# A change to a kernel

A Trainium2 kernel in raw Bass. Each change is traced through the code before it is run; then its result is given, and at the end why.

## The inputs

From the reference program:

~~~python
kernel_name = 'mk_decoder_preln_d2_seqx_r8_2d64e8'
~~~

The reference program's inputs, by name, type and shape:

~~~text
x: float32 [32, 64, 128]
ctx_512: float32 [32, 64, 64]
itok_BxS2xS_0_7: int32 [32, 64, 64]
L0_attn_wq: float32 [128, 128]
L0_attn_bq: float32 [128]
L0_attn_wk: float32 [128, 128]
L0_attn_bk: float32 [128]
L0_attn_wv: float32 [128, 128]
L0_attn_bv: float32 [128]
L0_attn_wo: float32 [128, 128]
L0_attn_bo: float32 [128]
L0_xattn_Wq: float32 [128, 1024]
L0_xattn_Wk: float32 [64, 1024]
L0_xattn_Wv: float32 [64, 1024]
L0_xattn_Wo: float32 [1024, 128]
L0_xattn_bo: float32 [128]
L0_ffn_W1: float32 [128, 32]
L0_ffn_b1: float32 [32]
L0_ffn_W2: float32 [32, 8]
L0_ffn_b2: float32 [8]
L0_ffn_Wa: float32 [8, 128, 512]
L0_ffn_Wb: float32 [8, 512, 128]
L1_attn_Wq: float32 [128, 128]
L1_attn_Wk: float32 [128, 128]
L1_attn_Wv: float32 [128, 128]
L1_attn_Wo: float32 [128, 128]
L1_attn_norm_w: float32 [16]
L1_xattn_proj_in: float32 [8, 256, 128]
L1_xattn_proj_out: float32 [8, 128, 256]
L1_ffn_Wr: float32 [128, 16]
L1_ffn_br: float32 [16]
L1_ffn_W1: float32 [16, 128, 512]
L1_ffn_W3: float32 [16, 128, 512]
L1_ffn_W2: float32 [16, 512, 128]
L1_ffn_gamma: float32 [16, 128]
L1_ffn_beta: float32 [16, 128]
~~~

## The kernel

This version passes the check below. Parts that the changes do not touch are left out, as marked.

~~~python
from contextlib import ExitStack
import numpy as np
import concourse.bass as bass
from concourse import mybir
from concourse.alu_op_type import AluOpType as ALU
ACT = mybir.ActivationFunctionType
AX = mybir.AxisListType
F32 = mybir.dt.float32
I32 = mybir.dt.int32
U32 = mybir.dt.uint32
F32R = mybir.dt.float32r
B, S, D = 32, 64, 128
P = 128
T = B * S // P
EPS = 1e-5
H0, DH0 = 16, 8
HX, DX = 16, 64
CD = 64
JX = HX * CD // P
E0, F0, K0, R0 = 8, 512, 3, 32
H1, D1 = 8, 16
EX, FX = 8, 256
E1, F1, K1 = 16, 512, 2
SLOTS = (K1 * B * S + E1 * (P - 1)) // P
CAP = T * P
SPARE_ROW = E1 * CAP
IDLE = K1 * B * S
CONST_WIDTHS = [P, P + H0, H1, P, P, E1, SLOTS, E1, K1 * T, 1]
G = 4
# ... lines 30 to 35 stand in the diff
ZHALVES = 2 * ZSLOTS
C0, CX, C1 = F0 // P, FX // P, F1 // P
ZONE_LAG, ENS_LAG = 5, 9
ZONE_PART, ENS_PART = E0 * F0 // T, EX * FX // T
class Tally:
    def __init__(self, sem, unit=1):
        self.sem, self.unit, self.n = sem, unit, 0
    def on(self, instruction):
        instruction.then_inc(self.sem, self.unit)
        self.n += self.unit
        return self.n
class NormSemaphores:
    def __init__(self, sem, name):
        self.moments, self.root, self.normed = sem(f"{name}_moments"), sem(f"{name}_root"), sem(f"{name}_normed")
        self.turned, self.moved = sem(f"{name}_turned"), sem(f"{name}_moved")
class Norm:
    def __init__(self, sems, base, buffers, turn, h_of, hT_of, rounds=False):
        self.h, self.stat, self.mv, self.ve, self.rstd = buffers
        self.turn, self.h_of, self.hT_of, self.rounds = turn, h_of, hT_of, rounds
        self.moments, self.root = sems.moments, sems.root
        self.normed, self.turned, self.moved, self.base = sems.normed, sems.turned, sems.moved, base
def build(nc, a, out):
    a = dict(a)
    a["routed_rows"] = nc.dram_tensor("routed_rows", (SPARE_ROW + P, D + 1), F32, kind="Internal").ap()
    a["answers"] = nc.dram_tensor("answers", (IDLE + SLOTS * P, D), F32, kind="Internal").ap()
    ctx = ExitStack()
    with ctx:
        def sem(name):
            return ctx.enter_context(nc.semaphore(name))
        def sb(name, shape, dt=F32, at=None):
            return (at or ctx).enter_context(nc.sbuf_tensor(name, shape, dt))
        def twice(name, shape, dt=F32, at=None):
            return [sb(f"{name}{u}", shape, dt, at) for u in range(2)]
        def row(src, parts=P):
            return src.rearrange("(o n) -> o n", o=1).to_broadcast([parts, src.shape[0]])
        PE, DVE, ACTE, POOL, SP = nc.tensor, nc.vector, nc.scalar, nc.gpsimd, nc.sync
        banks = ctx.enter_context(nc.psum_tensor("banks", [P, 8, 512], F32))
        bank = [banks[:, k, :] for k in range(8)]
        X = sb("X", [P, T, D])
# ... lines 75 to 78 left out
        ident, same_head0, head_of1, causal, before, ids, slot_start, first_rows, places_of, idle_place = (
            consts[:, c:c + w] for c, w in zip(cut, CONST_WIDTHS))
# ... lines 81 to 91 left out
        wpi, wpo = sb("wpi", [P, EX, FX]), sb("wpo", [P, EX, CX, D])
# ... lines 93 to 96 left out
        picked, gate = sb("picked", [P, G, S]), sb("gate", [P, T, EX])
# ... lines 98 to 128 left out
        zslot_w = sb("zslot_w", [P, ZSLOTS], at=w3)
        zx = twice("zx", [P, 2, P], at=w3)
        zhid, zhidT = twice("zhid", [P, F0], at=w3), twice("zhidT", [P, C0, P], at=w3)
        zy, YT = twice("zy", [P, D], at=w3), sb("YT", [P, B * S], at=w3)
        w3.close()
        wz.close()
        w13 = sb("w13", [P, 2, E1 * F1])
        wpi_high, wpi_low = sb("wpi_high", [P, EX, FX]), sb("wpi_low", [P, EX, FX])
        rows = twice("rows", [P, G, K1, D + 1])
        lg, both = sb("lg", [P, G, E1]), sb("both", [P, G, E1])
        hots = [sb(f"hot{k}", [P, G, E1]) for k in range(K1)]
        earlier = sb("earlier", [P, G + 1, E1])
        rk = sb("rk", [P, K1, G])
        best8, best8_at, best8_f = sb("best8", [P, T, 8]), sb("best8_at", [P, G, 8], U32), sb("best8_f", [P, K1, G])
        row_at = sb("row_at", [P, K1, G], U32)
        place = sb("place", [P, G, E1])
        shares = sb("shares", [P, K1, T])
        next_row = sb("next_row", [P, E1])
        ones = sb("ones", [P, P])
        stat4, mv4, ve4, rstd4 = sb("stat4", [P, G, 6]), sb("mv4", [P, G, 2]), sb("ve4", [P, G]), sb("rstd4", [P, G])
        taken8, taken_step = sb("taken8", [1, E1 + 1]), sb("taken_step", [1, E1])
        hT4 = chosen[:].rearrange("p t s -> p (t s)")[:, 0:G * P].bitcast(F32).rearrange("p (t n) -> p t n", t=G)
        size, end, gap, size_i = sb("size", [1, E1]), sb("end", [1, E1]), sb("gap", [1, E1]), sb("size_i", [1, E1], I32)
        slot_ef = sb("slot_ef", [1, SLOTS])
        slot_e, slot_g, slot_row = (sb(n, [1, SLOTS], U32) for n in ("slot_e", "slot_g", "slot_row"))
        w4 = ExitStack()
        kT, qT = twice("kT", [P, P], at=w4), twice("qT", [P, P], at=w4)
        v1 = [sb(f"v1_{u}", [P, H1, 2 * D1], at=w4) for u in range(3)]
        in_hid = [t[:].rearrange("p c n -> p (c n)") for t in ghid]
        q4 = [t[:, 8 * P:12 * P].rearrange("p (s i) -> p s i", s=4) for t in in_hid]
        sm = [t[:, 12 * P:16 * P].rearrange("p (h i) -> p h i", h=H1) for t in in_hid]
        in_weight = weight[:].rearrange("p t k -> p (t k)")
        in_chosen = chosen[:].rearrange("p t k -> p (t k)").bitcast(F32)
# ... lines 162 to 167 stand in the diff
        eps_col = o_tok[0][:, S + 16:S + 17]
        w4.close()
        w6 = ExitStack()
        xg, yn = twice("xg", [P, D + 1], at=w6), [sb(f"yn{u}", [P, D], at=w6) for u in range(ANSWERS)]
        places, answer_at = sb("places", [P, SLOTS], at=w6), [sb(f"answer_at{u}", [P, 1], U32, at=w6) for u in range(ANSWERS)]
        aside, gb = twice("aside", [P, 1], at=w6), twice("gb", [P, 2 * D], at=w6)
        w6.close()
        silu = [t[:, 0, :] for t in ghid]
        prodT = [t[:, 1, :].rearrange("p (c n) -> p c n", n=P) for t in ghid]
        got = w13[:].rearrange("p k f -> p (k f)")[:, 0:T * K1 * D].rearrange("p (t k d) -> p t k d", k=K1, d=D)
        pe_end, dve_end, act_end, pool_end = sem("pe_end"), sem("dve_end"), sem("act_end"), sem("pool_end")
        first_ld, cx_ld, r_ld = Tally(sem("first_loaded"), 16), Tally(sem("cross_weights_loaded"), 16), Tally(sem("router_loaded"), 16)
        a_ld, t_ld = Tally(sem("causal_weights_loaded"), 16), Tally(sem("router1_loaded"), 16)
        zones_ld, ens_ld = Tally(sem("zone_weights_loaded"), 16), Tally(sem("ensemble_weights_loaded"), 16)
        experts_ld, narrow_ld = Tally(sem("expert_weights_loaded"), 16), Tally(sem("expert_second_weights_loaded"), 16)
        g_ld = Tally(sem("gates_loaded"), 16)
        out_st, padded = Tally(sem("stored"), 16), Tally(sem("rows_padded"), 16)
        filled = Tally(sem("filled"))
        folded, fold_moved_v, fold_moved_a = sem("folded"), sem("fold_moved_by_vector"), sem("fold_moved_by_scalar")
        stream_norms, store_norms = NormSemaphores(sem, "stream_norm"), NormSemaphores(sem, "store_norm")
        n0 = Norm(stream_norms, 0, norm_sets[0], bank[0][:, 0:P], lambda n: norm_sets[0][0][n % 2][:], lambda n: hT[n % 2][:])
        n0_added = sem("n0_added")
        q_made, kv_made, parts_made, biased = (sem(n) for n in ("q_made", "kv_made", "map_parts_made", "kv_biased"))
        mapped, sums_made, sums_masked, applied, divided0 = (sem(n) for n in ("mapped", "sums_made", "sums_masked", "applied", "divided0"))
        o_turned0, o_moved0, projected0, streamed0 = (sem(n) for n in ("o_turned0", "o_moved0", "projected0", "streamed0"))
        nx = Norm(stream_norms, T, norm_sets[0], bank[6][:, 0:P], lambda n: norm_sets[0][0][n % 2][:], lambda n: hT[n % 2][:])
        nz = Norm(store_norms, 0, norm_sets[1], bank[6][:, P:2 * P], lambda n: norm_sets[1][0][n % 2][:], lambda n: HT[:, n, :], rounds=True)
        nx_added, nz_added, nz_lowered, nz_pooled = sem("nx_added"), sem("nz_added"), sem("nz_lowered"), sem("nz_pooled")
        keys_in, vals_in = [sem(f"keys_in{u}") for u in range(2)], [sem(f"vals_in{u}") for u in range(2)]
        queried, q_moved, scored, shifted, raised = (sem(n) for n in ("queried", "q_moved", "scored", "shifted", "raised"))
        summed, shared, p_turned, p_moved = (sem(n) for n in ("summed", "shared", "p_turned", "p_moved"))
        mixed, mix_moved, projectedx, streamedx = (sem(n) for n in ("mixed", "mix_moved", "projectedx", "streamedx"))
        wza_rounded, wza_lowered = sem("wza_rounded"), sem("wza_lowered")
        z_step, z_raised, z_hid, z_logits = Tally(sem("zone_step")), sem("zone_raised"), sem("zone_hid"), sem("zone_logits")
        z_tanh, pad_made, z_ranked, z_listed = sem("zone_tanh"), sem("pad_made"), sem("zone_ranked"), sem("zone_slots_listed")
        z_picked, z_widened, z_gated, z_turned, z_moved = (sem(n) for n in ("z_picked", "z_widened", "z_gated", "z_turned", "z_moved"))
        z_narrowed, z_weighed, z_y_turned, z_added = (sem(n) for n in ("z_narrowed", "z_weighed", "z_y_turned", "z_added"))
        z_back, z_streamed = sem("z_back"), sem("z_streamed")
        gate_step = sem("gate_step")
        n1 = Norm(stream_norms, 2 * T, norm_sets[0], bank[3][:, 3 * P:4 * P], lambda n: norm_sets[0][0][n % 2][:], lambda n: hT[n % 2][:])
        ne = Norm(store_norms, T, norm_sets[1], bank[7][:, 0:P], lambda n: norm_sets[1][0][n % 2][:], lambda n: HT[:, n, :], rounds=True)
        ne_lowered = sem("ne_lowered")
        wo1_scaled = sem("wo1_scaled")
        causal_made, qkv_made, qkv_moved, spread, scored1, masked = (sem(n) for n in (
            "causal_made", "qkv_made", "qkv_moved", "spread", "scored1", "masked"))
        mixed1, taken1, squared1, summed1, rooted1, root_spread = (sem(n) for n in (
# ... lines 214 to 220 stand in the diff
        rows_in, affine_in = [sem(f"rows_in{u}") for u in range(2)], [sem(f"affine_in{u}") for u in range(2)]
        answered = [sem(f"answered{u}") for u in range(ANSWERS)]
        x_turned, x_moved, noted, addressed = (sem(n) for n in ("x_turned", "x_moved", "noted", "addressed"))
        gate_up, value_up, gated, product = (sem(n) for n in ("gate_up", "value_up", "gated", "product"))
        h_turned, h_moved, narrowed1 = sem("h_turned"), sem("h_moved"), sem("narrowed1")
        y_moments, y_root, y_centred, y_done = (sem(n) for n in ("y_moments", "y_root", "y_centred", "y_done"))
        arrived = [Tally(sem(f"answers_loaded{i}"), 16) for i in range(PIECES)]
        added = sem("added")
        def run(step, n, count=T):
            if 0 <= n < count:
                step(n)
        def ends(engine, k):
            engine.wait_ge(pe_end, k)
            engine.wait_ge(dve_end, k)
            engine.wait_ge(act_end, k)
            engine.wait_ge(pool_end, k)
        def norm_moments(z, n):
            if n > 1:
                DVE.wait_ge(z.normed, z.base + n - 1)
                DVE.wait_ge(z.moments, 3 * (z.base + n - 1))
            DVE.bn_stats(z.stat[n % 2][:], X[:, n, :]).then_inc(z.moments, 1)
        def norm_gather(z, n):
            DVE.wait_ge(z.moments, 3 * (z.base + n) + 1)
            if n > 1:
                DVE.wait_ge(z.normed, z.base + n - 1)
            DVE.bn_aggr(z.mv[n % 2][:], z.stat[n % 2][:]).then_inc(z.moments, 1)
        def norm_invert(z, n):
            DVE.wait_ge(z.moments, 3 * (z.base + n) + 2)
            if n > 1:
                DVE.wait_ge(z.root, z.base + n - 1)
            DVE.tensor_scalar(z.ve[n % 2][:], z.mv[n % 2][:, 1:2], EPS, None, ALU.add).then_inc(z.moments, 1)
        def norm_root(z, n):
            POOL.wait_ge(z.moments, 3 * (z.base + n + 1))
# ... lines 254 to 256 left out
        def norm_apply(z, n):
# ... lines 258 to 261 left out
            DVE.tensor_scalar(z.h_of(n), X[:, n, :], z.mv[n % 2][:, 0:1], z.rstd[n % 2][:, 0:1],
# ... lines 263 to 268 left out
        def norm_move(z, n):
            ACTE.wait_ge(z.turned, z.base + n + 1)
            dst = z.hT_of(n)
            ACTE.activation(dst.bitcast(F32R) if z.rounds else dst, z.turn, ACT.Copy).then_inc(z.moved, 1)
        zeroed = 4
        def sync_first():
            first_ld.on(SP.dma_start(X[:], a["x"].rearrange("b s d -> (b s) d").rearrange("(t p) d -> p t d", p=P)))
# ... lines 276 to 407 left out
        def lin_stream(n):
            DVE.wait_ge(projected0, n + 1)
            DVE.wait_ge(n0_added, n + 1)
            DVE.tensor_tensor(X[:, n, :], X[:, n, :], bank[6][:, 0:P], ALU.add).then_inc(streamed0, 1)
# ... lines 412 to 435 left out
        def lin_turn_move(n):
# ... lines 437 to 439 left out
            ACTE.activation(oT[n % 2][:], bank[5][:, 0:P], ACT.Copy).then_inc(o_moved0, 1)
# ... lines 441 to 459 left out
        def lin_add(n):
            POOL.wait_ge(n0.normed, n0.base + n + 1)
            POOL.tensor_tensor(X[:, n, :], X[:, n, :], bo0[:], ALU.add).then_inc(n0_added, 1)
# ... lines 463 to 483 left out
        def scalar_fold():
            ends(ACTE, 1)
            ACTE.wait_ge(folded, JX)
            for k in range(2):
                ACTE.activation(wvo[:, 4 * k:4 * k + 4, :], bank[2 + k][:].rearrange("p (j n) -> p j n", j=4), ACT.Copy).then_inc(fold_moved_a, 1)
# ... lines 489 to 556 left out
        def cross_shift(n):
            u = n % 2
            for k in range(2):
# ... lines 560 to 564 left out
                DVE.tensor_reduce(top[u][:, heads], s, AX.X, ALU.max).then_inc(shifted, 1)
# ... lines 566 to 568 left out
        def cross_share(n):
            u = n % 2
            for k in range(2):
# ... lines 572 to 575 left out
                DVE.tensor_reduce(tot[u][:, heads], pr[u][:, heads, :], AX.X, ALU.add).then_inc(summed, 1)
                DVE.wait_ge(summed, 4 * n + 2 * k + 1)
                DVE.reciprocal(tot[u][:, heads], tot[u][:, heads]).then_inc(summed, 1)
        def cross_stream(n):
            DVE.wait_ge(projectedx, n + 1)
            DVE.wait_ge(nx_added, n + 1)
            DVE.tensor_tensor(X[:, n, :], X[:, n, :], bank[7][:, 0:D], ALU.add).then_inc(streamedx, 1)
# ... lines 583 to 593 left out
        def zone_lower(n):
            DVE.wait_ge(nz.moved, nz.base + n + 1)
            DVE.tensor_tensor(HT_low[:, n, :].bitcast(F32R), nz.turn, HT[:, n, :], ALU.subtract).then_inc(nz_lowered, 1)
            DVE.tensor_reduce(pooled[:, 2 * n:2 * n + 2], nz.turn.rearrange("p (b n) -> p b n", b=2), AX.X, ALU.add).then_inc(nz_pooled, 1)
# ... lines 598 to 622 left out
        def cross_raise(n):
            for k in range(2):
                heads = slice(8 * k, 8 * k + 8)
                ACTE.wait_ge(shifted, 4 * n + 2 * k + 2)
                ACTE.activation(pr[n % 2][:, heads, :], pr[n % 2][:, heads, :], ACT.Exp, scale=DX ** -0.5).then_inc(raised, 1)
        def cross_turn_move(n):
            for k in range(2):
# ... lines 630 to 632 left out
                ACTE.activation(prT[n % 2][:, 4 * k:4 * k + 4, :], bank[4 + k][:].rearrange("p (j n) -> p j n", j=4),
                                ACT.Copy).then_inc(p_moved, 1)
        def cross_mix_move(n):
            for b in range(2):
# ... lines 637 to 639 left out
                ACTE.activation(ov[n % 2][:, :, b * S:(b + 1) * S], bank[4 + b][:].rearrange("p (j n) -> p j n", j=JX),
                                ACT.Copy).then_inc(mix_moved, 1)
        def cross_query_move(n):
            for k in range(2):
# ... lines 644 to 646 left out
                ACTE.activation(qx[n % 2][:, 4 * k:4 * k + 4, :], bank[k][:].rearrange("p (j n) -> p j n", j=4),
                                ACT.Copy).then_inc(q_moved, 1)
# ... lines 649 to 658 left out
        def cross_add(n):
            POOL.wait_ge(nx.normed, nx.base + n + 1)
            POOL.tensor_tensor(X[:, n, :], X[:, n, :], box[:], ALU.add).then_inc(nx_added, 1)
        def zone_add(n):
            POOL.wait_ge(nz.normed, nz.base + n + 1)
            POOL.tensor_tensor(X[:, n, :], X[:, n, :], norm_sets[1][0][n % 2][:], ALU.add).then_inc(nz_added, 1)
# ... lines 665 to 761 left out
        def tensor_zones():
# ... lines 763 to 774 left out
            for g in range(GROUPS):
# ... lines 776 to 786 left out
        def zone_move(n):
# ... lines 788 to 790 left out
            ACTE.activation(zhidT[n % 2][:], bank[2 + n % 2][:].rearrange("p (c n) -> p c n", c=C0), ACT.Copy).then_inc(z_moved, 1)
        def zone_weigh(n):
# ... lines 793 to 795 left out
            ACTE.activation(zy[n % 2][:], bank[4 + n % 2][:, 0:D], ACT.Copy, scale=zslot_w[:, n:n + 1]).then_inc(z_weighed, 1)
        def scalar_zones():
# ... lines 798 to 800 left out
            ACTE.activation(rh[:], bank[6][0:R0, 0:B], ACT.Tanh, bias=rb1[:, 0:1], scale=1.0 / S).then_inc(z_tanh, 1)
# ... lines 802 to 811 left out
        def vector_zone_routes():
# ... lines 813 to 834 left out
            z.on(DVE.tensor_reduce(both0[:], hots0[:].rearrange("b k e -> b e k"), AX.X, ALU.add))
# ... lines 836 to 854 left out
            z.on(DVE.tensor_reduce(half_at[:], hots0[:], AX.X, ALU.add))
            DVE.wait_ge(z_raised, 1)
            z.on(DVE.tensor_reduce(one[:], best[:, first3], AX.X, ALU.add))
# ... lines 858 to 877 left out
        def gate_make(g, e, n):
# ... lines 879 to 884 left out
            DVE.tensor_reduce(gate[:, tiles, e:e + 1], picked[:], AX.X, ALU.add).then_inc(gate_step, 1)
        def vector_zones():
# ... lines 887 to 890 left out
            gates = [(g, e) for g in range(GROUPS) for e in range(E0)]
# ... lines 892 to 898 left out
            for g in range(GROUPS):
                tiles = slice(g * G, (g + 1) * G)
                DVE.wait_ge(z_back, g + 1)
                DVE.tensor_tensor(X[:, tiles, :], X[:, tiles, :], bank[g][:].rearrange("p (t d) -> p t d", t=G), ALU.add).then_inc(z_streamed, 1)
# ... lines 903 to 931 left out
        ups, narrows = banks[:, 0:2, :], bank[2]
# ... lines 933 to 937 left out
        TICKS = ENS_FROM + GROUPS * EX + 1
# ... lines 939 to 951 left out
        def expert_at(tick, step):
            n = tick - ENS_FROM
            if 0 <= n < GROUPS * EX:
                step(n // EX, n % EX, n)
# ... lines 956 to 977 left out
        def causal_mix(n):
            PE.wait_ge(masked, n + 1)
            for r in range(2):
                for q in range(4):
                    for b in range(2):
                        h = 2 * q + r
                        m = PE.matmul(mixes1[32 * q:32 * q + 32, b, chunk(r)], v1[n % 3][chunk(b), h, :], sm[n % 2][chunk(b), h, :],
                                      start=True, stop=True)
            m.then_inc(mixed1, 1)
        def causal_sum(n):
            PE.wait_ge(squared1, 2 * n + 2)
            if n > 0:
                PE.wait_ge(divided1, n)
            if n > 1:
                PE.wait_ge(streamed1, n - 1)
            for r in range(2):
                m = PE.matmul(sums1[:, 4 * r:4 * r + 4], sq1[n % 2][:, r].rearrange("p b i -> p (b i)"), pair_mean, start=True, stop=True)
            m.then_inc(summed1, 1)
        def causal_spread_root(n):
            PE.wait_ge(inverted1, n + 1)
            if n > 0:
                PE.wait_ge(streamed1, n)
            for r in range(2):
                for q in range(4):
                    m = PE.matmul(spread1[32 * q:32 * q + 32, r * P:(r + 1) * P], rt1[n % 2][:, 4 * r + q:4 * r + q + 1].to_broadcast([P, 32]),
                                  ident, start=True, stop=True)
            m.then_inc(root_spread, 1)
        def causal_out(n):
            PE.wait_ge(divided1, n + 1)
            PE.wait_ge(rooted1, min(n + 2, T))
            for r in range(2):
                m = PE.matmul(out1, on1[n % 2][:, r].rearrange("p b i -> p (b i)"), wo1[:, r, :], start=(r == 0), stop=(r == 1))
            m.then_inc(projected1, 1)
# ... lines 1011 to 1017 stand in the diff
                    PE.wait_ge(r_step.sem, r_at[g - 1, "chosen"])
                elif g > 1:
                    PE.wait_ge(r_step.sem, r_at[g - 2, "placed"])
            if n > 0:
                PE.wait_ge(ne_lowered, n)
            norm_turn(ne, n)
        def ens_widen(g, e, n):
            if e == 0:
                PE.wait_ge(ne.moved, ne.base + G * (g + 1))
                PE.wait_ge(ne_lowered, G * (g + 1))
            if n == 0:
                PE.wait_ge(wpi_lowered, T)
            for c in range(CX):
                if n > 0:
                    PE.wait_ge(e_raised, CX * (n - 1) + c + 1)
                f, tiles = slice(c * P, (c + 1) * P), slice(g * G, (g + 1) * G)
                PE.matmul(ups[:, c, :], wpi_high[:, e, f].bitcast(F32R), HT[:, tiles, :].bitcast(F32R), start=True, stop=False)
                PE.matmul(ups[:, c, :], wpi_low[:, e, f].bitcast(F32R), HT[:, tiles, :].bitcast(F32R), start=False, stop=False)
                PE.matmul(ups[:, c, :], wpi_high[:, e, f].bitcast(F32R), HT_low[:, tiles, :].bitcast(F32R), start=False, stop=True).then_inc(e_widened, 1)
# ... lines 1037 to 1043 stand in the diff
                                  start=(c == 0), stop=(c == CX - 1))
            m.then_inc(e_narrowed, 1)
        def route_turn(g, half, tick):
            if g > 0:
                PE.wait_ge(r_scored, g)
            if g < 2:
                PE.wait_ge(ne_lowered, through(tick))
                if g > 0:
                    PE.wait_ge(r_step.sem, r_at[g - 1, "placed"])
                if half:
                    PE.wait_ge(r_moved, 2 * g + half)
            else:
                PE.wait_ge(streamed1, T)
            for t in (2 * half, 2 * half + 1) if g < 2 else range(G):
                PE.wait_ge(r_step.sem, r_at[g, "normed"] - G + 1 + t)
                m = PE.transpose(turns_of(g, t), rows[g % 2][:, t, 0, 0:D], ident)
            m.then_inc(r_turned, 1)
        def route_score(g, tick):
            PE.wait_ge(ne_lowered, through(tick))
            PE.wait_ge(r_moved, moves_of[g] + (2 if g < 2 else 1))
            if g > 0:
                PE.wait_ge(r_step.sem, r_at[g - 1, "placed"])
            for t in range(G):
                m = PE.matmul(logits[:, t, :], hT4[:, t, :], wr[:], start=True, stop=True)
            m.then_inc(r_scored, 1)
        def route_rank(g, tick):
            PE.wait_ge(ne_lowered, through(tick))
            PE.wait_ge(r_step.sem, r_at[g, "chosen"])
            PE.matmul(flat(counts), ones[:], flat(earlier[:]), start=True, stop=False)
            PE.matmul(flat(ranks), before, flat(both[:]), start=False, stop=True).then_inc(r_ranked, 1)
        def tensor_layer():
            ends(PE, 4)
            PE.wait_ge(a_ld.sem, a_ld.n)
            PE.wait_ge(filled.sem, filled.n)
# ... lines 1078 to 1082 left out
            for k in range(TICKS):
                g, e = divmod(k - ENS_FROM, EX)
                middle, last = 0 < g < GROUPS - 1, g == GROUPS - 1
# ... lines 1086 to 1090 left out
                expert_at(k, ens_widen)
# ... lines 1092 to 1094 left out
                expert_at(k - 1, ens_narrow)
# ... lines 1096 to 1100 left out
                tile_at(k, ENS_LAG, ens_turn)
                if middle and e == 4:
                    route_score(g - 1, k)
                if middle and e == 6 or last and e == 4:
                    route_rank(g - 1, k)
        def ens_moments(n):
            DVE.wait_ge(streamed1, n + 1)
            norm_moments(ne, n)
            norm_gather(ne, n)
            norm_invert(ne, n)
        def causal_moments(n):
            norm_moments(n1, n)
            norm_gather(n1, n)
            norm_invert(n1, n)
        def causal_mask(n):
            DVE.wait_ge(scored1, n + 1)
            if n > 1:
                DVE.wait_ge(mixed1, n - 1)
            DVE.tensor_tensor(sm[n % 2].rearrange("p (g s) i -> p g s i", g=2), scores1.rearrange("p g (s i) -> p g s i", s=4),
                              causal_half.unsqueeze(1).unsqueeze(1).to_broadcast([P, 2, 4, S]), ALU.mult).then_inc(masked, 1)
        def causal_invert(n):
            DVE.wait_ge(rooted1, n + 1)
            DVE.reciprocal(rt1[n % 2], rt1[n % 2]).then_inc(inverted1, 1)
        def causal_divide(n):
            DVE.wait_ge(root_spread, n + 1)
            DVE.wait_ge(taken1, n + 1)
            if n > 1:
                DVE.wait_ge(projected1, n - 1)
            DVE.tensor_tensor(on1[n % 2].rearrange("p r b i -> p (r b i)"), o1[n % 2].rearrange("p r b i -> p (r b i)"), spread1,
                              ALU.mult).then_inc(divided1, 1)
        def causal_stream(n):
            DVE.wait_ge(projected1, n + 1)
            DVE.tensor_tensor(X[:, n, :], X[:, n, :], out1, ALU.add).then_inc(streamed1, 1)
        def ens_lower(n):
# ... lines 1135 to 1151 stand in the diff
                z.on(DVE.bn_stats(stat4[:, t, :], X[:, g * G + t, :]))
            for t in range(G):
                DVE.wait_ge(z.sem, z.n - G + 1)
                z.on(DVE.bn_aggr(mv4[:, t, :], stat4[:, t, :]))
            DVE.wait_ge(z.sem, z.n)
            z.on(DVE.tensor_scalar(ve4[:], mv4[:, :, 1], EPS, None, ALU.add))
            r_at[g, "moments"] = z.n
        def route_apply(g):
            z = r_step
            if g > 1:
                DVE.wait_ge(rows_sent, (g - 1) * K1 * G * 16)
                DVE.wait_ge(r_copied, g - 1)
            DVE.wait_ge(r_rooted, g + 1)
            for t in range(G):
                z.on(DVE.tensor_scalar(rows[g % 2][:, t, 0, 0:D], X[:, g * G + t, :], mv4[:, t, 0:1], rstd4[:, t:t + 1],
                                       ALU.subtract, ALU.mult))
            r_at[g, "normed"] = z.n
            z.on(DVE.tensor_copy(rows[g % 2][:, :, :, D], places_of.rearrange("p (t k) -> p t k", k=K1)[:, g * G:(g + 1) * G, :]))
        def route_choose(g):
            z = r_step
            DVE.wait_ge(r_scored, g + 1)
            DVE.wait_ge(z.sem, z.n)
            z.on(DVE.tensor_tensor(lg[:], logits, over_e(br[:]), ALU.add))
            DVE.wait_ge(z.sem, z.n)
            for t in range(G):
                z.on(DVE.max(best8[:, g * G + t, :], lg[:, t, :]))
            for t in range(G):
                DVE.wait_ge(z.sem, z.n - G + 1)
                z.on(DVE.max_index(best8_at[:, t, :], best8[:, g * G + t, :], lg[:, t, :]))
            DVE.wait_ge(z.sem, z.n)
            z.on(DVE.tensor_copy(best8_f[:], best8_at[:, :, 0:K1].rearrange("p t k -> p k t")))
            DVE.wait_ge(z.sem, z.n)
            for k in range(K1):
                z.on(DVE.tensor_tensor(hots[k][:], over_e(ids), best8_f[:, k, :].unsqueeze(2).to_broadcast([P, G, E1]), ALU.is_equal))
# ... lines 1186 to 1191 left out
        def route_place(g):
# ... lines 1193 to 1199 left out
            for k in range(K1):
                DVE.wait_ge(z.sem, z.n - K1 + 1)
                z.on(DVE.tensor_reduce(rk[:, k, :], hots[k][:], AX.X, ALU.add))
# ... lines 1203 to 1208 left out
        def vector_slots(first, count):
# ... lines 1210 to 1233 left out
            z.on(DVE.tensor_reduce(slot_ef[:, 0:count], past, AX.X, ALU.add))
# ... lines 1235 to 1239 left out
            z.on(DVE.tensor_reduce(slot_ef[:, 0:count], past, AX.X, ALU.add))
# ... lines 1241 to 1257 left out
        def vector_layer():
# ... lines 1259 to 1270 left out
            for k in range(TICKS):
                g, e = divmod(k - ENS_FROM, EX)
                middle, last = 0 < g < GROUPS - 1, g == GROUPS - 1
# ... lines 1274 to 1285 left out
                expert_at(k - 1, ens_stream)
# ... lines 1287 to 1299 left out
        def causal_project_move(n):
            u = n % 2
            ACTE.wait_ge(qkv_made, n + 1)
            if n > 1:
                ACTE.wait_ge(spread, n - 1)
                ACTE.wait_ge(scored1, n - 1)
            ACTE.activation(qT[u][:], bank[3][:, 0:P], ACT.Copy).then_inc(qkv_moved, 1)
            ACTE.activation(kT[u][:], bank[3][:, P:2 * P], ACT.Copy).then_inc(qkv_moved, 1)
            if n > 2:
                ACTE.wait_ge(mixed1, n - 2)
            ACTE.activation(v1[n % 3][:, :, 0:D1], bank[3][:, 2 * P:3 * P].rearrange("p (h d) -> p h d", h=H1), ACT.Copy).then_inc(qkv_moved, 1)
        def causal_square(n):
            ACTE.wait_ge(mixed1, n + 1)
            if n > 1:
                ACTE.wait_ge(summed1, n - 1)
                ACTE.wait_ge(divided1, n - 1)
            ACTE.activation(o1[n % 2].rearrange("p r b i -> p b r i"), mixes1.rearrange("p b (r i) -> p b r i", r=2), ACT.Copy).then_inc(taken1, 1)
            ACTE.wait_ge(taken1, n + 1)
            ACTE.activation(sq1[n % 2].rearrange("p r b i -> p (r b i)"), o1[n % 2].rearrange("p r b i -> p (r b i)"), ACT.Square).then_inc(squared1, 1)
            ACTE.wait_ge(squared1, 2 * n + 1)
            flat_sq = sq1[n % 2].rearrange("p r b i -> p (r b i)")
            ACTE.activation(flat_sq, flat_sq, ACT.Relu, bias=is_sum[:, 2:3]).then_inc(squared1, 1)
        def causal_root(n):
            ACTE.wait_ge(summed1, n + 1)
            if n > 1:
                ACTE.wait_ge(root_spread, n - 1)
            ACTE.activation(rt1[n % 2], sums1, ACT.Sqrt, scale=EPS, bias=eps_col).then_inc(rooted1, 1)
        wpi_f, wpi_hf, wpi_lf = (w[:].rearrange("p e f -> p (e f)") for w in (wpi, wpi_high, wpi_low))
        def ens_round(n):
            part = slice(n * ENS_PART, (n + 1) * ENS_PART)
            ACTE.activation(wpi_hf[:, part].bitcast(F32R), wpi_f[:, part], ACT.Copy).then_inc(wpi_rounded, 1)
        def ens_raise(g, e, n):
            for c in range(CX):
                ACTE.wait_ge(e_widened, CX * n + c + 1)
# ... lines 1334 to 1339 stand in the diff
                ACTE.wait_ge(r_scored, g)
            tiles = slice(2 * half, 2 * half + 2) if g < 2 else slice(0, G)
            turned = bank[7][:, P:3 * P] if g < 2 else bank[6]
            ACTE.activation(hT4[:, tiles, :], turned.rearrange("p (t n) -> p t n", n=P), ACT.Copy).then_inc(r_moved, 1)
        def route_copy(g):
            ACTE.wait_ge(r_step.sem, r_at[g, "normed"])
            if g > 1:
                ACTE.wait_ge(rows_sent, (g - 1) * K1 * G * 16)
            ACTE.activation(rows[g % 2][:, :, 1, 0:D], rows[g % 2][:, :, 0, 0:D], ACT.Copy).then_inc(r_copied, 1)
        def scalar_layer():
            ends(ACTE, 4)
            ACTE.preload_act_table(ACT.Sqrt)
            ACTE.wait_ge(a_ld.sem, a_ld.n)
            ACTE.wait_ge(filled.sem, filled.n)
            ACTE.wait_ge(ens_ld.sem, ens_ld.n)
            ACTE.wait_ge(causal_made, 9)
            for k in range(TICKS):
                g, e = divmod(k - ENS_FROM, EX)
                middle, last = 0 < g < GROUPS - 1, g == GROUPS - 1
                tile_at(k, 2, causal_project_move)
                run(ens_round, k)
                expert_at(k, ens_raise)
                tile_at(k, 4, causal_square)
                tile_at(k, 5, causal_root)
                tile_at(k, 1, causal_norm_move)
                if middle and e in (2, 3):
                    route_move(g - 1, e - 2)
                if last and e == 1:
                    route_move(g - 1)
# ... lines 1369 to 1374 stand in the diff
            POOL.wait_ge(qkv_moved, 3 * n + 1)
            if n > 1:
                POOL.wait_ge(scored1, n - 1)
            POOL.tensor_tensor(q4[u], qT[u][:].unsqueeze(1).to_broadcast([P, 4, P]),
                               quarter_of.unsqueeze(2).to_broadcast([P, 4, P]), ALU.mult).then_inc(spread, 1)
        def ens_remainder(n):
# ... lines 1381 to 1386 stand in the diff
                POOL.wait_ge(r_step.sem, r_at[g - 1, "normed"])
            POOL.tensor_tensor(rstd4[:], ve4[:], neghalf[:, 0:G], ALU.pow).then_inc(r_rooted, 1)
        def route_send(g, tiles=range(G)):
            POOL.wait_ge(r_step.sem, r_at[g, "placed"] - 1)
            POOL.wait_ge(r_copied, g + 1)
            for t in tiles:
                for k in range(K1):
                    POOL.indirect_dma_start(a["routed_rows"], bass.IndirectOffsetOnAxis(ap=row_at[:, k, t:t + 1], axis=0),
                                            rows[g % 2][:, t, k, :], None).then_inc(rows_sent, 16)
        def pool_causal_tables():
            h = head_of1.rearrange("p (q r) -> p r q", r=2)
            POOL.tensor_tensor(causal_half, causal[:, 0:S], causal[:, S:P], ALU.add).then_inc(causal_made, 1)
            POOL.tensor_tensor(quarter_of, head_of1[:, 0:4], head_of1[:, 4:8], ALU.add).then_inc(causal_made, 1)
            POOL.tensor_tensor(pairs_of, h[:, 0, :], h[:, 1, :], ALU.add).then_inc(causal_made, 1)
            POOL.tensor_tensor(is_sum[:, 1:3], h[:, 1, 0:2], h[:, 1, 2:4], ALU.add).then_inc(causal_made, 1)
            POOL.wait_ge(causal_made, 4)
            POOL.tensor_tensor(is_sum[:, 0:1], is_sum[:, 1:2], is_sum[:, 2:3], ALU.add).then_inc(causal_made, 1)
            POOL.wait_ge(causal_made, 5)
            POOL.tensor_scalar(is_sum[:, 3:4], is_sum[:, 0:1], 1.0 / D1 - 1.0 / D1 / EPS, 1.0 / D1 / EPS, ALU.mult, ALU.add).then_inc(causal_made, 1)
            POOL.tensor_scalar(is_sum[:, 2:3], is_sum[:, 0:1], -1.0, None, ALU.mult).then_inc(causal_made, 1)
            POOL.tensor_scalar(eps_col, neghalf[:, 0:1], -2.0 * EPS, None, ALU.mult).then_inc(causal_made, 1)
            POOL.wait_ge(causal_made, 6)
            POOL.tensor_tensor(pair_mean, pairs_of, is_sum[:, 3:4].to_broadcast([P, 4]), ALU.mult).then_inc(causal_made, 1)
        def pool_values():
            ends(POOL, 4)
            for v in v1:
                filled.on(POOL.memset(v[:], 1.0))
        def pool_layer():
            POOL.wait_ge(ens_ld.sem, ens_ld.n)
            POOL.wait_ge(padded.sem, padded.n)
            for k in range(TICKS):
                g, e = divmod(k - ENS_FROM, EX)
                tile_at(k, 0, lambda n: norm_root(n1, n))
# ... lines 1420 to 1425 stand in the diff
                    route_send(g - 2, (e,))
                if g == GROUPS - 1 and e == 5:
                    route_send(g - 1)
        def number_of(engine, table, n, last):
            return engine.value_load(table[0:1, n:n + 1], min_val=0, max_val=last)
        def expert_of(engine, kind, n):
            return zone_numbers(engine, kind, slot_e, n, 1, (E1 - 1) * F1)[0]
        def slots_listed(engine, n):
            if n == 0:
                engine.wait_ge(r_step.sem, r_at["slots", 0])
            if n == WHOLE:
                engine.wait_ge(r_step.sem, r_at["slots", WHOLE])
        def slot_turn(n):
            u = n % 2
            PE.wait_ge(rows_in[u], 16 * (n // 2 + 1))
            if n > 1:
# ... lines 1442 to 1448 stand in the diff
            PE.wait_ge(x_moved, n + 1)
            if n > 1:
                PE.wait_ge(product, n - 1)
            PE.matmul(bank[2 * u][:], hT[u][:], w13[:, 0, bass.ds(e, F1)], start=True, stop=True).then_inc(gate_up, 1)
            PE.matmul(bank[2 * u + 1][:], hT[u][:], w13[:, 1, bass.ds(e, F1)], start=True, stop=True).then_inc(value_up, 1)
        def slot_turn_hidden(n):
            PE.wait_ge(product, n + 1)
# ... lines 1456 to 1462 stand in the diff
        def slot_narrow(n, e):
            PE.wait_ge(h_moved, n + 1)
            if n > 0:
                PE.wait_ge(y_centred, n)
            for c in range(C1):
                m = PE.matmul(bank[5][:, 0:D], prodT[n % 2][:, c, :], narrow_mem[:, bass.ds(e + c * D, D)], start=(c == 0), stop=(c == C1 - 1))
            m.then_inc(narrowed1, 1)
        def tensor_experts():
            last = GROUPS - 1
            PE.wait_ge(experts_ld.sem, experts_ld.n)
            PE.wait_ge(narrow_ld.sem, narrow_ld.n)
            e = {}
            for m in range(SLOTS + 5):
                run(lambda n: slot_narrow(n, e[n]), m - 4, SLOTS)
                run(slot_turn, m - 1, SLOTS)
                if 0 <= m - 2 < SLOTS:
                    slots_listed(PE, m - 2)
                    e[m - 2] = expert_of(PE, mybir.EngineType.PE, m - 2)
                run(slot_turn_hidden, m - 3, SLOTS)
                if m == 2:
                    route_turn(last, 0, TICKS)
                run(lambda n: slot_widen(n, e[n]), m - 2, SLOTS)
                if m == 3:
                    route_score(last, TICKS)
                if m == 4:
                    route_rank(last, TICKS)
        def slot_x_move(n):
            ACTE.wait_ge(x_turned, n + 1)
            if n > 1:
                ACTE.wait_ge(value_up, n - 1)
            ACTE.activation(hT[n % 2][:], bank[2 * (n % 2)][:, 0:P], ACT.Copy).then_inc(x_moved, 1)
        def slot_gate(n):
            ACTE.wait_ge(gate_up, n + 1)
            if n > 1:
                ACTE.wait_ge(h_turned, n - 1)
            else:
                ACTE.wait_ge(e_narrowed, GROUPS * EX)
            ACTE.activation(silu[n % 2], bank[2 * (n % 2)][:], ACT.Silu).then_inc(gated, 1)
        def slot_hidden_move(n):
# ... lines 1502 to 1504 left out
            ACTE.activation(prodT[n % 2], bank[4][:].rearrange("p (c n) -> p c n", c=C1), ACT.Copy).then_inc(h_moved, 1)
        def scalar_experts():
            last = GROUPS - 1
# ... lines 1508 to 1551 left out
        def vector_experts():
            last = GROUPS - 1
# ... lines 1554 to 1583 left out
        def pool_experts():
            last = GROUPS - 1
# ... lines 1586 to 1594 left out
        def slot_load(n):
# ... lines 1596 to 1598 left out
            if n == 0:
                SP.wait_ge(rows_sent, (GROUPS - 1) * K1 * G * 16)
            if n == WHOLE:
                SP.wait_ge(rows_sent, GROUPS * K1 * G * 16)
# ... lines 1603 to 1626 left out
        def sync_answers():
# ... lines 1628 to 1630 left out
            for i in range(PIECES):
                SP.wait_ge(added, 2 * PIECE * (i + 1))
                out_st.on(SP.dma_start(o_view[:, piece(i), :], X[:, piece(i), :]))
# ... lines 1634 to 1645 left out
        def vector_answers():
# ... lines 1647 to 1655 left out
            for i in range(PIECES):
                DVE.wait_ge(arrived[i].sem, 16)
                for k in range(K1):
                    for t in range(i * PIECE, (i + 1) * PIECE):
                        if k:
                            DVE.wait_ge(added, done - PIECE + 1)
                        DVE.scalar_tensor_tensor(out=X[:, t, :], in0=got[:, t, k, :], scalar=shares[:, k, t:t + 1], in1=X[:, t, :],
# ... lines 1663 to 1709 left out
~~~

## The check

Each version is built for the chip and then run in the instruction-level simulator with its race detector on. The run must end, and the outputs must be finite and agree with the reference within bounds. A version can fail by a data race, a semaphore race, a deadlock, NaN or inf, wrong values, a read of memory that it has not written, or a refusal by the build. The simulator fills memory that was never written with NaN and refuses most reads of bytes that still belong to an earlier tile.

## Change 1, to the kernel above

~~~diff
--- before.py
+++ after.py
@@ -30,6 +30,7 @@
 GROUPS = T // G
 WHOLE = -(-((GROUPS - 1) * G * P * K1 - E1 * (P - 1)) // P)
 PIECE = 2
+BY_DVE = G - 1
 ANSWERS = 4
 PIECES = T // PIECE
 ZSLOTS = (K0 * B + E0) // 2
@@ -162,6 +163,7 @@
         sq1, o1, on1 = ([m.rearrange("p (r b i) -> p r b i", r=2, b=2) for m in two] for two in (
             (in_weight[:, 0:2 * P], in_chosen[:, 4 * P:6 * P]), (in_weight[:, 2 * P:4 * P], in_chosen[:, 6 * P:8 * P]),
             (in_weight[:, 4 * P:6 * P], picked[:].rearrange("p t k -> p (t k)"))))
+        scaled = [in_weight[:, 6 * P:7 * P], in_weight[:, 7 * P:8 * P]]
         rt1 = [m[:] for m in twice("rt1_", [P, H1], at=w4)]
         causal_half = o_tok[0][:, 0:S]
         quarter_of, pairs_of, is_sum, pair_mean = (o_tok[0][:, S + 4 * k:S + 4 * k + 4] for k in range(4))
@@ -214,7 +216,8 @@
             "mixed1", "taken1", "squared1", "summed1", "rooted1", "root_spread"))
         inverted1, divided1, projected1, streamed1 = (sem(n) for n in ("inverted1", "divided1", "projected1", "streamed1"))
         wpi_rounded, wpi_lowered = sem("wpi_rounded"), sem("wpi_lowered")
-        e_widened, e_raised, e_narrowed, e_streamed = (sem(n) for n in ("e_widened", "e_raised", "e_narrowed", "e_streamed"))
+        e_widened, e_raised, e_narrowed, e_streamed, e_scaled, e_added = (sem(n) for n in (
+            "e_widened", "e_raised", "e_narrowed", "e_streamed", "e_scaled", "e_added"))
         rows_sent, r_scored, r_raised, r_ranked, r_copied = (sem(n) for n in ("rows_sent", "r_scored", "r_raised", "r_ranked", "r_copied"))
         r_rooted, r_turned, r_moved = sem("r_rooted"), sem("r_turned"), sem("r_moved")
         r_step = Tally(sem("route_step"))
@@ -1011,7 +1014,9 @@
         def ens_turn(n):
             g, e = divmod(2 * n + ENS_LAG - ENS_FROM, EX)
             if g > 0:
-                PE.wait_ge(r_moved, 2 * (g - 1) + (e > 2) + (e >= 3))
+                moves = 2 * (g - 1) + (2 if e > 2 else 0)
+                if moves:
+                    PE.wait_ge(r_moved, moves)
                 if e > 6:
                     PE.wait_ge(r_step.sem, r_at[g - 1, "placed"])
                 elif e > 4:
@@ -1037,7 +1042,8 @@
         def ens_narrow(g, e, n):
             PE.wait_ge(e_raised, CX * n + CX)
             if n > 0:
-                PE.wait_ge(e_streamed, G * n)
+                PE.wait_ge(e_streamed, BY_DVE * n)
+                PE.wait_ge(e_scaled, n)
             for j in range(G):
                 for c in range(CX):
                     m = PE.matmul(narrows[:, j * P:(j + 1) * P], ghid[e % 2][:, c, j * P:(j + 1) * P], wpo[:, e, c, :],
@@ -1135,17 +1141,18 @@
             DVE.wait_ge(ne.moved, ne.base + n + 1)
             DVE.tensor_tensor(HT_low[:, n, :].bitcast(F32R), ne.turn, HT[:, n, :], ALU.subtract).then_inc(ne_lowered, 1)
         def ens_stream(g, e, n):
-            DVE.wait_ge(e_narrowed, n + 1)
+            DVE.wait_ge(e_scaled, n + 1)
             DVE.wait_ge(streamed1, G * (g + 1))
             if n > 0:
-                DVE.wait_ge(e_streamed, G * n)
-            for j in range(G):
+                DVE.wait_ge(e_streamed, BY_DVE * n)
+            for j in range(BY_DVE):
                 t = g * G + j
                 DVE.scalar_tensor_tensor(out=X[:, t, :], in0=narrows[:, j * P:(j + 1) * P], scalar=gate[:, t, e:e + 1], in1=X[:, t, :],
                                          op0=ALU.mult, op1=ALU.add).then_inc(e_streamed, 1)
         def route_begin(g):
             z = r_step
-            DVE.wait_ge(e_streamed, G * EX * (g + 1))
+            DVE.wait_ge(e_streamed, BY_DVE * EX * (g + 1))
+            DVE.wait_ge(e_added, EX * (g + 1))
             if g > 0:
                 DVE.wait_ge(z.sem, z.n)
             for t in range(G):
@@ -1334,6 +1341,12 @@
                 if n > 1 and c == 0:
                     ACTE.wait_ge(e_narrowed, n - 1)
                 ACTE.activation(ghid[n % 2][:, c, :], ups[:, c, :], ACT.Relu).then_inc(e_raised, 1)
+        def ens_scale(g, e, n):
+            t = g * G + BY_DVE
+            ACTE.wait_ge(e_narrowed, n + 1)
+            if n > 1:
+                ACTE.wait_ge(e_added, n - 1)
+            ACTE.activation(scaled[n % 2], narrows[:, BY_DVE * P:], ACT.Copy, scale=gate[:, t, e:e + 1]).then_inc(e_scaled, 1)
         def route_move(g, half=0):
             ACTE.wait_ge(r_turned, moves_of[g] + half + 1)
             if g > 0:
@@ -1369,6 +1382,7 @@
                 tile_at(k, ENS_LAG, lambda n: norm_move(ne, n))
                 if middle and e == 3 or last and e == 2:
                     route_copy(g - 1)
+                expert_at(k - 1, ens_scale)
             ACTE.preload_act_table(ACT.Silu)
         def causal_spread(n):
             u = n % 2
@@ -1381,6 +1395,13 @@
             part = slice(n * ENS_PART, (n + 1) * ENS_PART)
             POOL.wait_ge(wpi_rounded, n + 1)
             POOL.tensor_tensor(wpi_lf[:, part].bitcast(F32R), wpi_f[:, part], wpi_hf[:, part], ALU.subtract).then_inc(wpi_lowered, 1)
+        def ens_add(g, e, n):
+            t = g * G + BY_DVE
+            POOL.wait_ge(e_scaled, n + 1)
+            POOL.wait_ge(streamed1, G * (g + 1))
+            if n > 0:
+                POOL.wait_ge(e_added, n)
+            POOL.tensor_tensor(X[:, t, :], X[:, t, :], scaled[n % 2], ALU.add).then_inc(e_added, 1)
         def route_root(g):
             POOL.wait_ge(r_step.sem, r_at[g, "moments"])
             if g > 0:
@@ -1420,6 +1441,7 @@
                 tile_at(k, 2, causal_spread)
                 tile_at(k, 8, lambda n: norm_root(ne, n))
                 run(ens_remainder, k)
+                expert_at(k - 1, ens_add)
                 if 0 < g < GROUPS and e == 0:
                     route_root(g - 1)
                 if 1 < g < GROUPS and e < G:
@@ -1442,7 +1464,8 @@
                 PE.wait_ge(gated, n - 1)
             else:
                 PE.wait_ge(e_raised, GROUPS * EX * CX)
-                PE.wait_ge(e_streamed, GROUPS * EX * G)
+                PE.wait_ge(e_streamed, GROUPS * EX * BY_DVE)
+                PE.wait_ge(e_scaled, GROUPS * EX)
             PE.transpose(bank[2 * u][:, 0:P], xg[u][:, 0:D], ident).then_inc(x_turned, 1)
         def slot_widen(n, e):
             u = n % 2
@@ -1456,7 +1479,7 @@
             if n > 0:
                 PE.wait_ge(h_moved, n)
             else:
-                PE.wait_ge(e_streamed, GROUPS * EX * G)
+                PE.wait_ge(e_streamed, GROUPS * EX * BY_DVE)
             for c in range(C1):
                 m = PE.transpose(bank[4][:, c * P:(c + 1) * P], silu[n % 2][:, c * P:(c + 1) * P], ident)
             m.then_inc(h_turned, 1)
~~~

### Trace

1. Hunks in order.
 - `BY_DVE = G - 1` gives 3.
 - `scaled` is two 128-column views of `in_weight`, 6P:7P and 7P:8P.
 - New semaphores are `e_scaled` and `e_added`.
 - `ens_turn` has a rewritten `r_moved` wait.
 - `ens_narrow` waits `e_streamed` 3n and `e_scaled` n.
 - `ens_stream` waits `e_scaled` n+1 and handles three tiles.
 - `route_begin` waits 24(g+1) on `e_streamed` and 8(g+1) on `e_added`.
 - `ens_scale` is new on ScalarE, at the end of each tick.
 - `ens_add` is new on Pool, before `route_root`.
 - `slot_turn` and `slot_turn_hidden` have new totals.

2. Sizes. X is [P,16,128], and T = 32*64/128 = 16 with G = 4, so GROUPS is 4 and there are 32 expert steps. The declaration of `weight` is left out. Its siblings `chosen` and `weight` have the same flattened use; `chosen` is sliced up to 8P = 1024 columns, which matches T*S = 1024. Printed users of `in_weight` stop at 6P (`sq1`/`o1`/`on1`). Columns 768:1024 are therefore free among the printed views. Earlier zone reads of `weight` lie before `ends(ACTE, 4)`.

3. Operand rules. `ens_scale` reads `narrows[:, 384:512]` in PSUM as fp32 and writes SBUF, with a [P,1] scale; `zone_weigh` has the same form. The Pool add has X and `scaled`, both in SBUF, so the rule that GpSimd cannot touch PSUM is kept. `gate` was written by VectorE in the zone phase, and `ends(ACTE, 4)` waits `dve_end`.

4. Could ScalarE and VectorE read bank 2 together? The Trainium skill's PSUM page states that two engines on one bank and quadrant collide even when both read. `ens_scale(n)` increments `e_scaled` to n+1 on completion, and `ens_stream(n)` starts with `DVE.wait_ge(e_scaled, n + 1)`. The reads are sequential.

5. Could TensorE overwrite bank 2 too early? For n=1 it waits `e_streamed` 3 and `e_scaled` 1; the three VectorE increments and one ScalarE increment belong to step 0. For n=31 the values are 93 and 31. VectorE cannot reach step n before it has issued 3n increments, so 3n means all earlier reads. Matmul to both readers: `e_narrowed` n+1 gates ScalarE, and through `e_scaled` it gates VectorE. Ordered on both sides.

6. Buffers `scaled[n % 2]`. Step 2 rewrites buffer 0; it waits `e_added` 1, which is `ens_add(0)` done. Step 31 waits 30, which is step 29 done, the last reader of buffer 1. Pool waits `e_scaled` n+1 before reading. Write-after-read and read-after-write are both covered.

7. X tile t = 4g+3. VectorE no longer writes it in `ens_stream`. Pool waits `streamed1` 4(g+1), so `causal_stream` has landed. Does the norm on VectorE still read that tile? `ens_add` follows `e_scaled`, `e_narrowed`, `e_raised`, `e_widened`, and `ens_widen` at e=0 waits `ne.moved` for 4(g+1) tiles. That comes after the transpose and `norm_apply`, hence after all reads for statistics. Successive Pool adds on one tile wait `e_added` n. The next printed VectorE reader is `bn_stats` in `route_begin`, which waits `e_added` 8(g+1): 8 for group 0, 32 for group 3. These equal the add counts. `route_apply` and the answers come after it on VectorE.

8. `ens_turn` wait. The old value was 2(g-1)+(e>2)+(e>=3). For integer e both terms switch at 3, so the new value is equal; at g=1, e<=2 it is 0 and the wait is vacuous. No order is lost.

9. Handoff to the slots. `slot_turn` for n=0 waits `e_streamed` 96 and `e_scaled` 32; the increments are 32*3 and 32. Slot 1 writes bank 2 later on the same queue, behind those waits. `slot_turn_hidden` at n=0 waits 96, which is reachable. An unchanged total of 128 would hang; no printed line keeps it, and the left-out lines cannot be checked.

10. Deadlock, steady state. At tick k TensorE runs `ens_widen(k)`, then `ens_narrow(k-1)`, which needs `e_scaled` from the end of ScalarE tick k-1 and VectorE's `ens_stream` of tick k-1. ScalarE reaches `ens_scale(k-1)` at the end of tick k. `ens_add(k-1)` follows in Pool tick k. `ens_scale` itself needs an add from two ticks earlier. No cycle among these.

11. Does ScalarE wait, ahead of `ens_scale` in tick k, on VectorE work that sits behind `ens_stream` in the same tick? `norm_move(ne)` needs `ens_turn`, which needs `norm_apply` of `ne`. `route_move` at last e==1 needs `route_apply`. `route_copy` at last e==2 needs the same. A cycle would arise if VectorE issued those applies after `ens_stream` in that same tick. The VectorE loop has its lines before and after `expert_at(k - 1, ens_stream)` left out, so this cannot be settled; no printed line shows such a cycle.

12. The same question at e=0 for Pool. `route_begin(g)` now waits `e_added` 8(g+1), whose last add is in Pool tick e=0, behind `norm_root(ne)`, and ahead of `route_root`. The add being placed before `route_root` is needed, since that one waits on "moments". `norm_root(ne)` needs `ens_moments`; its place relative to `route_begin` is left out as well.

13. `route_send(g-1)` in Pool at last e==5 waits for "placed". VectorE ticks 6 and 7 need `ens_scale` of steps 5 and 6, which need `e_added` from steps 3 and 4. Those were issued in Pool ticks 4 and 5, before the send. VectorE can go on to place through tick 7.

14. Semaphore total. The printed names sum to about 154 with the two new ones, below the 256 on the core, of which some are reserved. Each new semaphore is incremented by one engine only, so no wait can be met by a foreign increment. The rounding path is unchanged.

15. Weighing. No printed line gives a fault. The riskiest new access is Pool's write of X[:, 4g+3] against VectorE's `bn_stats`, closed by `DVE.wait_ge(e_added, EX * (g + 1))`. The bank 2 double read is closed by `DVE.wait_ge(e_scaled, n + 1)`. What remains is a possible queue-order cycle in the left-out VectorE loop. The forecast is a pass, with deadlock the main alternative.

Verdict before the run: it passes the check (chance of passing: 74 in 100).

### Result

The version passed the check. It also gave the right result on a Trainium2 chip.

## Why change 1 passed

A near version failed with a data race:

~~~text
PsumBankConflict: PSUM bank conflict (core 0): Activation READ(banks) and the earlier DVE READ(banks) both use PSUM bank 2, partitions 0-31, and nothing orders them: the earlier instruction is DVE instruction #823 and engine Activation is only synchronized with DVE instructions through #819.
[cut]
~~~

From that version to this one:

~~~diff
--- before.py
+++ after.py
@@ -1142,5 +1142,5 @@
             DVE.tensor_tensor(HT_low[:, n, :].bitcast(F32R), ne.turn, HT[:, n, :], ALU.subtract).then_inc(ne_lowered, 1)
         def ens_stream(g, e, n):
-            DVE.wait_ge(e_narrowed, n + 1)
+            DVE.wait_ge(e_scaled, n + 1)
             DVE.wait_ge(streamed1, G * (g + 1))
             if n > 0:
@@ -1442,9 +1442,9 @@
                 tile_at(k, 8, lambda n: norm_root(ne, n))
                 run(ens_remainder, k)
+                expert_at(k - 1, ens_add)
                 if 0 < g < GROUPS and e == 0:
                     route_root(g - 1)
                 if 1 < g < GROUPS and e < G:
                     route_send(g - 2, (e,))
-                expert_at(k - 1, ens_add)
                 if g == GROUPS - 1 and e == 5:
                     route_send(g - 1)
~~~

The change gives PSUM bank 2 (`narrows`) two readers. VectorE takes three tiles in `ens_stream`, and ScalarE takes the fourth in `ens_scale`. By the Trainium skill's PSUM page, two engines on one bank and quadrant collide even when both only read and touch disjoint columns.

`DVE.wait_ge(e_scaled, n + 1)` lets VectorE read only after step n's ScalarE read has completed. In the other direction, the next `ens_narrow` waits for `BY_DVE * n` on `e_streamed` and n on `e_scaled`, and the next `ens_scale` waits for that matmul.

The near version had `DVE.wait_ge(e_narrowed, n + 1)`, so both engines started from the same matmul increment. The message reports this case: an Activation read and an earlier DVE read of bank 2, with nothing ordering them. It names no functions; `ens_scale` and `ens_stream` of one step are the likely pair.

The other hunk closes a second fault. With `ens_add` behind `route_root(g - 1)` at e = 0, Pool waits for "moments". `route_begin(g - 1)` gives these only after `e_added` reaches `EX * g`, and the last of those adds sits behind Pool's own wait. That is a deadlock by the code, not run: the message shows only the bank conflict.

The trace in hindsight. Step 4 decided it, with step 5 for the reverse direction. Recounted: 93 and 31 at n=31, 96 and 32 at the handoff, `e_added` 8 and 32 at `route_begin`, and 154 printed semaphores all hold. Step 12 also saw that the add must stand before `route_root`.

Step 2 rested on a guess about the size and earlier use of `weight`. Steps 11 and 12 rested on the left-out VectorE loop. The pass settles these doubts for the simulator: there is no queue cycle, and no conflict over `scaled` was found. The run on the chip gave the right result.

To carry over. When part of a PSUM bank's evacuation moves to a second engine, check that the two reads are ordered with each other, and not only after the matmul. When one engine's new work feeds a later wait on its own queue, check that it is issued before that wait.
